# A change to a kernel

A Trainium2 kernel in raw Bass. Each change is traced through the code before it is run; then its result is given, and at the end why.

## The inputs

From the reference program:

~~~python
kernel_name = 'mk_perceiver_d2_seqx_r8_da69f1'
~~~

The reference program's inputs, by name, type and shape:

~~~text
x: float32 [2, 128, 128]
ctx_1024: float32 [2, 2048, 128]
mask_Bx1xSxS2_ff0: float32 [2, 1, 128, 2048]
L0_xattn_wq: float32 [128, 16, 8]
L0_xattn_wk: float32 [128, 16, 8]
L0_xattn_wv: float32 [128, 16, 8]
L0_xattn_wo: float32 [16, 8, 128]
L0_attn_W_dq: float32 [64, 128]
L0_attn_W_uq: float32 [128, 64]
L0_attn_W_dkv: float32 [64, 128]
L0_attn_W_uk: float32 [128, 64]
L0_attn_W_uv: float32 [128, 64]
L0_attn_W_o: float32 [128, 128]
L0_ffn_W: float32 [8, 128, 128]
L0_ffn_b: float32 [8, 128]
L0_ffn_logits: float32 [8]
L0_ffn_u: float32 [8]
L1_xattn_Wq: float32 [128, 128]
L1_xattn_Wk: float32 [128, 128]
L1_xattn_Wv: float32 [128, 128]
L1_xattn_Wo: float32 [128, 128]
L1_xattn_bo: float32 [128]
L1_attn_attn_w: float32 [384, 128]
L1_attn_attn_b: float32 [384]
L1_attn_out_w: float32 [128, 128]
L1_attn_out_b: float32 [128]
L1_ffn_router_weight: float32 [16, 128]
L1_ffn_e_bias: float32 [16]
L1_ffn_gate_w: float32 [16, 64, 128]
L1_ffn_up_w: float32 [16, 64, 128]
L1_ffn_down_w: float32 [16, 128, 64]
L1_ffn_sh_gate_w: float32 [128, 128]
L1_ffn_sh_up_w: float32 [128, 128]
L1_ffn_sh_down_w: float32 [128, 128]
~~~

## The kernel

This version passes the check below. Parts that the changes do not touch are left out, as marked.

~~~python
from contextlib import ExitStack
import numpy as np
import concourse.bass as bass
from concourse import mybir
F32 = mybir.dt.float32
BF16 = mybir.dt.bfloat16
U16 = mybir.dt.uint16
U32 = mybir.dt.uint32
I32 = mybir.dt.int32
ALU = mybir.AluOpType
ACT = mybir.ActivationFunctionType
AX = mybir.AxisListType
P = 128
B = 2
H = 16
HD = P // H
SK = 2048
NP = H // 2
NN = NP * B
# ... lines 20 to 27 left out
HOFF = 64
# ... lines 29 to 32 left out
NORMS = ("n0", "n1a", "n1b", "n2a", "n2b", "n3a", "n3b", "n4a", "n4b", "n5")
HALVES = dict(n1a=(0,), n1b=(1,), n2a=(0,), n2b=(1,), n3a=(0,), n3b=(1,), n4a=(0,), n4b=(1,))
# ... lines 35 to 44 left out
SCALE = float(HD) ** -0.5
# ... lines 46 to 52 left out
PK_B = dict(w_oT=0, w_uv=128, w_uk=192, wk1=256, wv1=384, wq1=512, wo1=640, aq=768, ak=896, av=1024,
            aoT=1152, router=1280, hsel=1296, qsel=1300, sel_o=1304, bq=1432, bk=1433,
# ... lines 55 to 61 left out
PK_M = dict(gate=0, up=1152, down=2304)
PK_M_W = 3456
K1_BANK = (0, 1, 2, 3)
S_BANK = ((0, 1, 2, 3), (4, 5, 6, 7))
# ... lines 66 to 72 stand in the diff
FOLDS = (0, 1, 2)
RING_BANK = (4, 5, 6)
def ring_slots():
    slots = {}
    for l in range(2):
        last = [(l, "q", 0)]
        for n in range(NN):
            for k in range(4):
                if k == 3 and n + 1 < NN:
                    last.append((l, "q", n + 1))
                last += [(l, "b", n, 2 * k), (l, "b", n, 2 * k + 1)]
                if k == 1 and n in FOLDS and l == 0:
# ... lines 85 to 91 stand in the diff
        first = len(slots)
        slots.update({key: (first + i, RING_BANK[i % 3]) for i, key in enumerate(last)})
    return slots
SLOT = ring_slots()
def perceiver_kernel(nc, packA, packB, packC, packR, packM, ffnW, ffnb, mask, ctxT, selq_d, selk_d, rep_d, cm_d, out):
    with ExitStack() as ctx:
# ... lines 98 to 100 left out
        def S(name):
            if name not in sems:
                sems[name] = ctx.enter_context(nc.semaphore(name))
            return sems[name]
# ... lines 105 to 122 left out
        q_rows = sb("q_rows", [P, NP, B * P], BF16)
# ... lines 124 to 130 left out
        o_all = sb("o_all", [P, NP, P])
        o_rec = sb("o_rec", [P, P])
        oT = sb("oT", [P, B * P])
        x = wA[:, 0:B * P].rearrange("p (b d) -> p b d", b=B)
        st = sb("st", [P, B, 6])
        mv = sb("mv", [P, B, 2])
        ve = sb("ve", [P, B])
        mhalf = sb("mhalf", [P, B])
        y0 = sb("y0", [P, B])
        yt = sb("yt", [P, B])
        rstd = sb("rstd", [P, B])
        xn = sb("xn", [P, B, P])
# ... lines 143 to 145 left out
        kexp = halves[:, :, 0:4 * P].rearrange("p b (j k) -> p b j k", j=4)
# ... lines 147 to 152 left out
        k_s = sb("k_s", [P, B, P])
        bq_s = sb("bq_s", [P, 1])
# ... lines 155 to 161 left out
        xo, ol_sb = att[:, 0, :], attT
# ... lines 163 to 168 left out
        gum = sb("gum", [1, 64])
        gidx = sb("gidx", [1, 8], U32)
        wsel = sb("wsel", [P, P])
        bsel = sb("bsel", [P, P])
        biases = sb("biases", [P, 3, P])
# ... lines 174 to 199 left out
        def B_(k, w=P):
            return wB[:, PK_B[k]:PK_B[k] + w]
# ... lines 202 to 207 left out
        sel_o = B_("sel_o", 128)
        WK = [A_("wk0"), B_("wk1")]
        WV = [A_("wv0"), B_("wv1")]
        WQ = [A_("wq0"), B_("wq1")]
        WO = [A_("wo0"), B_("wo1")]
        o_sums, l_sums = bank[:, 6, 2 * P:3 * P], bank[:, 6, 3 * P:4 * P]
        x_out = bank[:, 6, P:2 * P]
        def norms(ph):
            return NORMS.index(ph) + 1
        def turns(ph):
            return sum(p not in ("n1a", "n4a") for p in NORMS[:NORMS.index(ph) + 1])
        def rows_of(ph, b):
            return sum(len(HALVES.get(p, (0, 1))) for p in NORMS[:NORMS.index(ph)]) + HALVES.get(ph, (0, 1)).index(b) + 1
        def span(ph):
            bs = HALVES.get(ph, (0, 1))
            return slice(bs[0], bs[-1] + 1)
        def slot_no(*key):
            return SLOT[key][0] + 1
# ... lines 226 to 243 left out
        def _(sp):
# ... lines 245 to 254 left out
            def store_k(l, b, half):
                sp.wait_ge(S("k_low"), 8 * l + 4 * b + 2 * half + 2)
                t = half * SK // 2
                for kp in range(PARTS):
                    first = K_BASE[kp] // HD
                    dst = kscr[l, b, first:first + K_TIMES[kp], :, :, t:t + SK // 2].rearrange("s h d t -> (h d) s t")
                    src = kparts[:, kp, b * SK + t:b * SK + t + SK // 2].unsqueeze(1)
                    sp.dma_start(dst, src.to_broadcast([P, K_TIMES[kp], SK // 2])).then_inc(S(f"k_stored{b}"), 16)
# ... lines 263 to 265 left out
            def cross_k(l, n):
                if n % NP == (l == 0 and n < NP):
                    sp.wait_ge(S(f"k_stored{n // NP}"), 16 * STORES * (l + 1))
                if l or n >= U:
                    g = NN * l + n - U
                    sp.wait_ge(S("slot_full"), slot_no(g // NN, "b", g % NN, 7))
                load_k(l, n % NP, n // NP, n % U)
# ... lines 273 to 285 left out
            sp.dma_start(biases[:, :, :].rearrange("p k d -> p (k d)"),
                         packR[0:1, PK_R["bo1"]:PK_R["bo1"] + 3 * P].to_broadcast([P, 3 * P])).then_inc(S("in_bias"), 16)
            for n in range(8, NN):
# ... lines 289 to 292 left out
            sp.wait_ge(S("idx"), 1)
            idx = sp.value_load(gidx[0:1, 0:1], min_val=0, max_val=7)
            sp.dma_start(wsel[:, :], ffnW[bass.ds(idx, 1), :, :]).then_inc(S("in_sel"), 16)
            sp.dma_start(bsel[:, :], ffnb[bass.ds(idx, 1), :].to_broadcast([P, P])).then_inc(S("in_sel"), 16)
# ... lines 297 to 303 left out
            for n in range(8, NN):
# ... lines 305 to 309 left out
        def _(pool):
# ... lines 311 to 314 left out
            def norm(ph):
                r = span(ph)
                pool.wait_ge(S("norm_var"), norms(ph))
                pool.tensor_tensor(y0[:, r], ve[:, r], mhalf[:, r], ALU.pow).then_inc(S("norm_y0"), 1)
            def clear_v(b):
                pool.wait_ge(S("pv_done"), 4 * NP * (b + 1))
                pool.memset(v32[:, b, :, :], 0.0).then_inc(S("v32_zero"), 1)
                pool.wait_ge(S("v32_zero"), b + 1)
                pool.memset(v32[:, b, :, HD:HD + 1], 1.0).then_inc(S("v32_ones"), 1)
            def expand_q(l, b):
# ... lines 325 to 339 stand in the diff
                    .then_inc(S("v_biased"), 1)
            def prep_k(l, c):
                pool.wait_ge(S("k_mid"), 4 * l + c + 1)
                cols = slice(c * 512, (c + 1) * 512)
                pool.tensor_tensor(kparts[:, 2, cols], k_rest[c][:, :], kparts[:, 1, cols], ALU.subtract) \
                    .then_inc(S("k_low"), 1)
            def split_q():
                q = slice(P, 2 * P)
                pool.wait_ge(S("q_full"), 2)
                pool.tensor_tensor(q_rest[:, q], q_rest[:, q], q_parts[:, 0, q], ALU.subtract).then_inc(S("q_pool"), 1)
# ... lines 350 to 352 left out
                pool.tensor_tensor(q_parts[:, 2, q], q_rest[:, q], q_parts[:, 1, q], ALU.subtract) \
                    .then_inc(S("q_split2"), 1)
            def split_k(l, i):
                cols = slice((4 + i) * 512, (5 + i) * 512)
# ... lines 357 to 363 left out
                pool.tensor_tensor(k_rest[i][:, :], s_sb[:, i, :], kparts[:, 0, cols], ALU.subtract) \
# ... lines 365 to 368 left out
                pool.tensor_tensor(kparts[:, 2, cols], k_rest[i][:, :], kparts[:, 1, cols], ALU.subtract) \
                    .then_inc(S("k_low"), 1)
            def cross(l):
                g0 = NN * l
                for i in range(4 - K_LATE[l]):
                    split_k(l, i)
                for n in range(NN):
# ... lines 376 to 378 left out
                    if g >= 2:
                        pool.wait_ge(S("slot_full"), slot_no((g - 2) // NN, "q", (g - 2) % NN))
                    pool.tensor_copy(m3[:, :, HR], negm[n % 2][:, :]).then_inc(S("m_high"), 1)
                    pool.wait_ge(S("m_high"), g + 1)
                    pool.tensor_tensor(m3[:, :, HR + 1], negm[n % 2][:, :], m3[:, :, HR], ALU.subtract) \
                        .then_inc(S("m_rows"), 1)
                    if n < K_LATE[l]:
# ... lines 386 to 397 stand in the diff
            pool.tensor_copy(ident_b[:, :], ident).then_inc(S("idents"), 1)
            for c in range(4):
                prep_k(0, c)
            pool.wait_ge(S("m_zero"), 2)
            cross(0)
            for c in range(4):
                prep_k(1, c)
# ... lines 405 to 416 left out
            for f in range(2):
                pool.wait_ge(S("f_inner"), f + 1)
                pool.wait_ge(S("f_weight"), 1)
                pool.tensor_tensor(f_h[:, f, :], f_h[:, f, :], f_c[:, f, :], ALU.mult).then_inc(S("f_scaled"), 1)
        @block.scalar
        def _(act):
# ... lines 423 to 425 left out
            def link(ins):
                chain[0] += 1
                ins.then_inc(S("act_link"), 1)
                act.wait_ge(S("act_link"), chain[0])
            def copy(dst, src, scale=1.0):
                return act.activation(dst, src, ACT.Copy, scale=scale)
            def prep_k(l, c):
                act.wait_ge(S("k_proj"), 4 * l + c + 1)
                if l and c == 0:
                    act.wait_ge(S("k_stored0"), 16 * STORES)
                copy(kparts[:, 0, c * 512:(c + 1) * 512], bank[:, k_bank(l, c), :]).then_inc(S("k_high"), 1)
# ... lines 437 to 447 left out
            def half_q(l, b, src):
                if l:
                    act.wait_ge(S("bq_s"), 1)
                    return act.activation(q_s[:, b, :], src, ACT.Identity, bias=bq_s[:, :], scale=SCALE)
                return copy(q_s[:, b, :], src, SCALE)
            def half_k(l, b, src):
                if l:
                    return act.activation(k_s[:, b, :], src, ACT.Identity, bias=B_("bk", 1))
                return copy(k_s[:, b, :], src)
# ... lines 457 to 459 left out
            def query(l):
                act.wait_ge(S("q_proj"), l + 1)
                copy(q_parts[:, 0, :], bank[:, 1, 0:256], SCALE).then_inc(S("q_high"), 1)
# ... lines 463 to 466 left out
            def cross(l):
                g0 = NN * l
                def put_qe(n):
                    act.wait_ge(S("slot_full"), slot_no(l, "q", n))
                    copy(q_exp[n % 2][:, :], slot_bank(l, "q", n)[:, 0:P]).then_inc(S("slot_free"), 1)
                def take_o(first, end):
                    act.wait_ge(S("pv_done"), 4 * (g0 + end))
                    if first >= NP:
                        act.wait_ge(S("slot_full"), slot_no(l, "sums", 0))
                    elif l:
                        act.wait_ge(S("o_summed"), l)
                    a, w = first % NP, end - first
                    copy(o_all[:, a:a + w, :], bank[:, 7, first % 4 * P:(first % 4 + w) * P]
                         .rearrange("p (u q) -> p u q", q=P)).then_inc(S("o_taken"), 1)
                def take_sums():
                    act.wait_ge(S("slot_full"), slot_no(l, "sums", 0))
                    if l:
                        act.wait_ge(S("o_first"), l)
                    copy(ol_sb[:, :], slot_bank(l, "sums", 0)[:, 0:2 * P]).then_inc(S("slot_free"), 1)
                def exp_unit(n, j):
                    act.wait_ge(S("slot_full"), slot_no(l, "b", n, j))
                    if j % 2 == 0 and 4 * (g0 + n) + j // 2 >= 2:
                        act.wait_ge(S("pv_done"), 4 * (g0 + n) + j // 2 - 1)
                    act.activation(probs[:, j % 4, :], slot_bank(l, "b", n, j), ACT.Exp).then_inc(S("slot_free"), 1)
                def take_x(n):
                    act.wait_ge(S("slot_full"), slot_no(l, "x", n))
# ... lines 493 to 503 stand in the diff
                    last.then_inc(S("slot_free"), 1)
                def take_pieces(n):
                    act.wait_ge(S("slot_full"), slot_no(l, "piece", n))
                    copy(q_rows[:, n:n + 2, P:2 * P], slot_bank(l, "piece", n)[:, 0:2 * P]
                         .rearrange("p (i q) -> p i q", i=2)).then_inc(S("slot_free"), 1)
                def take_fold(n):
                    act.wait_ge(S("slot_full"), slot_no(l, "fold", n))
# ... lines 511 to 514 left out
                        last = copy(w_g[:, :], made[:, 2 * P:3 * P])
                    elif n == 1:
                        copy(k_effT[:, :], made[0:64, 0:P])
                        last = copy(wv_eff[:, :], made[:, P:2 * P])
# ... lines 519 to 525 stand in the diff
                        prep_v(0, 4 + i)
                else:
                    act.wait_ge(S("q_proj"), 3)
                    copy(q_parts[:, 0, P:2 * P], x_out, SCALE).then_inc(S("q_full"), 1)
                    copy(q_rest[:, P:2 * P], x_out, SCALE).then_inc(S("q_full"), 1)
# ... lines 531 to 533 left out
                for n in range(NN):
                    for j in range(8):
                        if j == 6 and n + 1 < NN:
                            put_qe(n + 1)
                        exp_unit(n, j)
                        if j == 1 and n in TAKES:
                            take_o(*TAKES[n])
                        if j == 3 and n in FOLDS and l == 0:
# ... lines 542 to 548 stand in the diff
                        if l == 0 and (n, j) in k1_after:
                            prep_k(1, k1_after[n, j])
                take_o(NN - 1, NN)
            def self_attention(l):
                def exp_fill(b):
                    act.wait_ge(S("s_neg"), 2 * l + b + 1)
                    act.activation(e_fill[:, b, :].rearrange("p (g j) -> p g j", g=4),
                                   s_max_of(b), ACT.Exp,
                                   bias=B_("fill", 1)).then_inc(S("e_fill"), 1)
# ... lines 558 to 567 left out
                half_k(l, 1, bank[:, 4, 0:P]).then_inc(S("k_s"), 1)
# ... lines 569 to 589 left out
            link(act.activation(gum[:, 0:8], R_("u", 8), ACT.Ln))
            act.activation(gum[:, 8:16], gum[:, 0:8], ACT.Ln, scale=-1.0).then_inc(S("gum_ln"), 1)
            act.wait_ge(S("gum_shift"), 1)
            act.activation(gum[:, 24:32], gum[:, 16:24], ACT.Exp).then_inc(S("gum_exp"), 1)
            act.wait_ge(S("gum_sum"), 1)
            act.activation(gum[:, 33:34], gum[:, 32:33], ACT.Ln).then_inc(S("gum_lse"), 1)
            act.wait_ge(S("gum_lse"), 1)
            act.activation(gum[:, 62:63], gum[:, 33:34], ACT.Exp, scale=-1.0)
            for c in range(3):
                prep_k(0, c)
            norm("n0")
            prep_k(0, 3)
# ... lines 602 to 635 left out
            copy(q_parts[:, 0, 0:P], bank[:, 1, 0:P], SCALE).then_inc(S("q_high"), 1)
# ... lines 637 to 659 left out
        def _(dve):
            chain = [0]
            def link(ins):
                chain[0] += 1
                ins.then_inc(S("dve_link"), 1)
                dve.wait_ge(S("dve_link"), chain[0])
# ... lines 666 to 674 left out
            def stats(b):
                link(V.bn_stats(st[:, b, :], x[:, b, :]))
                link(V.bn_aggr(mv[:, b, :], st[:, b, :]))
            def variance(ph):
                r = span(ph)
                V.tensor_scalar(ve[:, r], mv[:, r, 1], EPS, None, ALU.add).then_inc(S("norm_var"), 1)
            def rows(ph):
                bs, r = HALVES.get(ph, (0, 1)), span(ph)
                dve.wait_ge(S("norm_y0"), norms(ph))
                for b in bs:
                    last = V.scalar_tensor_tensor(yt[:, b:b + 1], y0[:, b:b + 1], ve[:, b:b + 1], y0[:, b:b + 1],
                                                  ALU.mult, ALU.mult)
                link(last)
                link(V.scalar_tensor_tensor(rstd[:, r], yt[:, r], -3.0, y0[:, r], ALU.add, ALU.mult))
                for b in bs:
                    V.tensor_scalar(xn[:, b, :], x[:, b, :], mv[:, b, 0:1], rstd[:, b:b + 1],
                                    ALU.subtract, ALU.mult).then_inc(S("norm_xn"), 1)
            def norm(ph, before=None):
                for b in range(B):
                    last = V.bn_stats(st[:, b, :], x[:, b, :])
                link(last)
                for b in range(B):
                    last = V.bn_aggr(mv[:, b, :], st[:, b, :])
                link(last)
                variance(ph)
                if before:
                    before()
                rows(ph)
# ... lines 703 to 723 stand in the diff
                dve.wait_ge(S("k_high"), k + 1)
                V.tensor_tensor(k_rest[c][:, :], bank[:, k_bank(l, c), :], kparts[:, 0, cols], ALU.subtract) \
                    .then_inc(S("k_rest1"), 1)
                if l or c < 2:
                    dve.wait_ge(S("k_rest1"), k + 1)
                    V.tensor_copy(kparts[:, 1, cols], k_rest[c][:, :]).then_inc(S("k_mid"), 1)
            def query(l):
                q = slice(0, P if l else 2 * P)
                dve.wait_ge(S("q_high"), l + 1)
                link(V.scalar_tensor_tensor(q_rest[:, q], bank[:, 1, q], SCALE, q_parts[:, 0, q],
                                            ALU.mult, ALU.subtract))
# ... lines 735 to 747 stand in the diff
                              bank[:, Q_BANK[k], :].rearrange("p (i q) -> p i q", i=2)).then_inc(S("q_rows2"), 1)
            def cross(l):
                g0 = NN * l
                def maxima(n, w):
                    dve.wait_ge(S("a_done"), 4 * (g0 + n) + w + 1)
                    V.tensor_reduce(mx[n % 2][:, w, :], bank[:, 2 * (w % 2):2 * (w % 2) + 2, :], AX.X, ALU.max) \
                        .then_inc(S("max_done"), 1)
                def negate(n):
                    dve.wait_ge(S("max_done"), 4 * (g0 + n + 1))
# ... lines 757 to 762 left out
                    V.tensor_copy(q_rows[:, 4:8, 0:P].rearrange("p (g i) q -> p g i q", g=2),
                                  bank[:, 4:6, 0:2 * P].rearrange("p g (i q) -> p g i q", i=2)).then_inc(S("q_rows2"), 1)
                for w in range(4):
                    maxima(0, w)
# ... lines 767 to 801 stand in the diff
                        dve.wait_ge(S("sa_done"), 2 * l + b + 1)
                    if l == 0 and b == 0 and i == 0:
                        dve.wait_ge(S("neg_zero"), 1)
                    last = V.tensor_reduce(s_max_of(b)[:, 2 * i:2 * i + 2, :],
                                           bank[:, S_BANK[b][2 * i]:S_BANK[b][2 * i] + 2, :].rearrange("p g (j k) -> p g j k", j=4),
                                           AX.X, ALU.max, negate=True)
                    if l and i:
                        link(last)
                        last = V.tensor_scalar(s_max_of(b), s_max_of(b), B_("nfill", 1), None, ALU.min)
                    if i:
                        last.then_inc(S("s_neg"), 1)
                def finish(b):
                    if l:
# ... lines 815 to 818 left out
                        link(V.tensor_tensor(o_fill[:, b, :, :], suf,
                                             e_fill[:, b, :].unsqueeze(2).to_broadcast([P, H, VW]), ALU.mult))
                    dve.wait_ge(S("o_back"), 2 * l + b + 1)
                    o = bank[:, BACK_BANK[b], :].rearrange("p (h w) -> p h w", w=VP)
                    if l:
                        link(V.tensor_tensor(o_fill[:, b, :, :], o_fill[:, b, :, :], o[:, :, 0:VW], ALU.add))
                        o = o_fill[:, b, :, :]
                    link(V.reciprocal(s_rec[:, b, :], o[:, :, HD]))
                    V.tensor_tensor(att[:, b, :].rearrange("p (h d) -> p h d", h=H), o[:, :, 0:HD],
                                    s_rec[:, b, :].unsqueeze(2).to_broadcast([P, H, HD]), ALU.mult) \
# ... lines 829 to 833 left out
                stats(1)
                variance(ph)
                rows(ph)
                s_max(0, 1)
                expand_k(l, 1)
# ... lines 839 to 842 left out
                if within:
                    dve.wait_ge(S("norm_xn"), rows_of(ph, 1))
# ... lines 845 to 849 left out
                if l == 0:
                    link(V.tensor_tensor(x[:, 0, :], att[:, 0, :], x[:, 0, :], ALU.add))
                    stats(0)
                    variance("n2a")
                finish(1)
                dve.wait_ge(S("att"), 2 * l + 2)
                if l == 0:
                    rows("n2a")
                    link(V.tensor_tensor(x[:, 1, :], att[:, 1, :], x[:, 1, :], ALU.add))
                    stats(1)
                    variance("n2b")
                else:
                    for b in range(B):
                        dve.wait_ge(S("att_out"), b + 1)
                        link(V.tensor_tensor(x[:, b, :], bank[:, PV_BANK[b], 0:P], x[:, b, :], ALU.add))
                        stats(b)
            dve.wait_ge(S("in_R"), 16)
            link(V.tensor_reduce(gum[:, 34:35], R_("logits", 8), AX.X, ALU.max))
            V.tensor_scalar(gum[:, 16:24], R_("logits", 8), gum[:, 34:35], None, ALU.subtract) \
                .then_inc(S("gum_shift"), 1)
            def gum_sum():
                dve.wait_ge(S("gum_exp"), 1)
                V.tensor_reduce(gum[:, 32:33], gum[:, 24:32], AX.X, ALU.add).then_inc(S("gum_sum"), 1)
            dve.wait_ge(S("in_A"), 16)
            norm("n0", gum_sum)
            for c in range(4):
                prep_k(0, c)
            query(0)
            dve.wait_ge(S("in_mask0"), 16)
            V.tensor_scalar(s_sb[:, 4:8, :].rearrange("p w n -> p (w n)"), mask_s[:, 0, :], 0.0, None, ALU.not_equal,
                            ALU.add, accum_out=flag_f[:, 0:1])
            dve.wait_ge(S("in_mask1"), 16)
            V.tensor_scalar(probs[:, 2:4, :].rearrange("p w n -> p (w n)"), mask_s[:, 1, 0:SK // 2], 0.0, None,
                            ALU.not_equal, ALU.add, accum_out=flag_f[:, 3:4])
# ... lines 884 to 890 left out
            def add_bias(bias, ready):
                ready()
                link(V.tensor_tensor(x[:, :, :], x[:, :, :], bias.unsqueeze(1).to_broadcast([P, B, P]), ALU.add))
            self_attention(0)
            def add_choice(ph, b):
                dve.wait_ge(S("norm_xn"), rows_of(ph, b))
                link(V.tensor_tensor(x[:, b, :], x[:, b, :], bsel[:, :], ALU.add))
            def add_ff(b):
                dve.wait_ge(S("ff_out"), b + 1)
                link(V.tensor_tensor(x[:, b, :], bank[:, (1, 4)[b], 0:P], x[:, b, :], ALU.add))
                stats(b)
                variance(("n3a", "n3b")[b])
# ... lines 903 to 905 left out
            rows("n2b")
            add_choice("n2b", 1)
            rows("n3a")
            add_ff(1)
            query(1)
            rows("n3b")
            dve.wait_ge(S("norm_xn"), rows_of("n3b", 1))
            cross(1)
            self_attention(1, lambda: add_bias(biases[:, 2, :], lambda: None))
            variance("n5")
            rows("n5")
            dve.wait_ge(S("r_exp"), 1)
            link(V.tensor_scalar(r_e[:, :, :], r_e[:, :, :], 1.0, None, ALU.add))
            link(V.reciprocal(r_sc[:, :, :], r_e[:, :, :]))
            V.tensor_tensor(r_scb[:, :, :], r_sc[:, :, :],
                            bank[:, 1, 64:64 + E].unsqueeze(1).to_broadcast([P, B, E]), ALU.add).then_inc(S("r_biased"), 1)
            dve.wait_ge(S("r_biased"), 1)
            g4 = r_scb[:, :, :].rearrange("p b (g k) -> p (b g) k", k=4)
            V.tensor_tensor(r_six[:, :, 0:3], g4[:, :, 0:3], g4[:, :, 1:4], ALU.add)
            V.tensor_tensor(r_six[:, :, 3:5], g4[:, :, 0:2], g4[:, :, 2:4], ALU.add)
            link(V.tensor_tensor(r_six[:, :, 5:6], g4[:, :, 0:1], g4[:, :, 3:4], ALU.add))
# ... lines 927 to 949 left out
            link(V.tensor_scalar(r_sum[:, :], r_sum[:, :], 1e-20, None, ALU.add))
            link(V.reciprocal(r_sum[:, :], r_sum[:, :]))
            link(V.scalar_tensor_tensor(comb[:, :, :], r_sum[:, :].unsqueeze(2).to_broadcast([P, B, E]), ROUTED_SCALE,
                                        r_mr2[:, :, :], ALU.mult, ALU.mult))
            link(V.tensor_copy(comb_parts[:, :, 0, :], comb[:, :, :]))
            link(V.tensor_tensor(comb_rest[:, :, :], comb[:, :, :], comb_parts[:, :, 0, :], ALU.subtract))
            link(V.tensor_copy(comb_parts[:, :, 1, :], comb_rest[:, :, :]))
            V.tensor_tensor(comb_parts[:, :, 2, :], comb_rest[:, :, :], comb_parts[:, :, 1, :], ALU.subtract) \
                .then_inc(S("comb"), 1)
            for f in range(FB1):
                dve.wait_ge(S("f_silu"), f + 1)
                V.tensor_tensor(f_h[:, f, :], f_t[:, f, :], bank[:, f_bank(f), 256:512], ALU.mult) \
                    .then_inc(S("f_inner"), 1)
            for f in range(2, FB):
                dve.wait_ge(S("f_inner"), f + 1)
                dve.wait_ge(S("rep_done"), f // 2 + 1)
                V.tensor_tensor(f_h[:, f, :], f_h[:, f, :],
                                bank[:, r_bank(f // 2), f % 2 * 256:(f % 2 + 1) * 256], ALU.mult).then_inc(S("f_scaled2"), 1)
            for b in range(B):
                dve.wait_ge(S("down_done"), 1)
                V.tensor_tensor(x[:, b, :], bank[:, b, 0:P], x[:, b, :], ALU.add).then_inc(S("y_ready"), 1)
        @block.tensor
        def _(pe):
# ... lines 973 to 978 left out
            def prep_k(l, c):
                if l == 0:
                    pe.wait_ge(S(f"in_ctx{c // 2}"), 16)
                mm(bank[:, k_bank(l, c), :], WK[l], ctxT_s[:, c * 512:(c + 1) * 512]).then_inc(S("k_proj"), 1)
# ... lines 983 to 988 left out
            def early_k(l, i):
# ... lines 990 to 993 left out
                elif i >= 2:
# ... lines 995 to 1005 left out
            def transpose_xn(ph):
                keep_clock(*KEEP_NORM[ph])
                for b in range(B):
                    pe.wait_ge(S("norm_xn"), rows_of(ph, b))
                    last = T.transpose(bank[:, 0, b * P:(b + 1) * P], xn[:, b, :], ident)
# ... lines 1011 to 1014 left out
            def group(g):
                return slice(32 * g, 32 * g + 32)
            def mask(b, t, groups):
                for c in range(4):
                    for g in groups:
                        mm(bank[group(c), S_BANK[b][g], :].rearrange("p (j k) -> p j k", j=4),
                           ident_b[group(g), group(g)], cm[group(g), t, c, :].unsqueeze(1).to_broadcast([32, 4, P]),
                           stop=False)
            def weights_self(l):
                return (B_("aq"), B_("ak"), B_("av")) if l else (w_g[:, :], wk_eff[:, :], wv_eff[:, :])
# ... lines 1025 to 1029 left out
            def half_turn(ph, out_):
                b = HALVES[ph][0]
                pe.wait_ge(S("norm_xn"), rows_of(ph, b))
                T.transpose(out_, xn[:, b, :], ident).then_inc(S("norm_xnTp"), 1)
# ... lines 1034 to 1036 left out
            def half_place():
                for i in range(2):
                    for s in range(PARTS):
                        for g in range(4):
                            r = slice(32 * g, 32 * g + 32)
# ... lines 1042 to 1045 left out
            def place_pieces(p):
                pe.wait_ge(S("slot_free"), slot_no(1, "piece", p) - 3)
                if p == 0:
                    pe.wait_ge(S("q_split2"), 1)
                r = slice(p // 2 * 32, p // 2 * 32 + 32)
# ... lines 1051 to 1056 left out
            def place_q():
                for i in range(2):
                    for s in range(PARTS):
                        for g in range(4):
                            r = slice(32 * g, 32 * g + 32)
# ... lines 1062 to 1065 left out
            def cross(l, masked):
                g0 = NN * l
                def slot_ready(*key):
                    if slot_no(*key) > slot_no(l, "q", 0) + 2:
                        pe.wait_ge(S("slot_free"), slot_no(*key) - 3)
                def make_x(n):
                    wq, wk, wv = weights_self(l)
                    out_ = slot_bank(l, "x", n)[:, 0:P]
                    slot_ready(l, "x", n)
# ... lines 1075 to 1087 stand in the diff
                    last.then_inc(S("slot_full"), 1)
                def fold(n):
                    out_ = slot_bank(0, "fold", n)
                    slot_ready(0, "fold", n)
                    if n == 0:
                        pe.wait_ge(S("in_C"), 32)
                        mm(out_[0:64, 0:P], B_("w_uv", 64), B_("w_oT"))
                        mm(out_[:, P:2 * P], C_("w_uqT"), C_("w_dq"))
                        last = mm(out_[:, 2 * P:3 * P], C_("w_dq"), C_("w_uqT"))
                    elif n == 1:
                        pe.wait_ge(S("slot_free"), slot_no(0, "fold", 0))
                        mm(out_[0:64, 0:P], B_("w_uk", 64), w_gT[:, :])
                        last = mm(out_[:, P:2 * P], C_("w_dkv"), v_eff[:, :])
                    else:
                        pe.wait_ge(S("slot_free"), slot_no(0, "fold", 1))
                        last = mm(out_[:, 0:P], C_("w_dkv"), k_effT[:, :])
                    last.then_inc(S("slot_full"), 1)
                def put_exp(n):
# ... lines 1106 to 1109 left out
                    mm(out_, ident_b[:, :], q_rows[:, n % NP, (n // NP) * P:(n // NP + 1) * P], start=False) \
                        .then_inc(S("slot_full"), 1)
                def a_ready(n, w):
                    if g0 + n == 0:
                        pe.wait_ge(S("k_first"), w + 1)
                    elif w == 0:
                        pe.wait_ge(S(f"k_loaded{n % U}"), K_LOADS * 16 * ((g0 + n) // U + (n % U > 0)))
                    if 4 * (g0 + n) + w >= 2:
                        pe.wait_ge(S("max_done"), 4 * (g0 + n) + w - 1)
                def a_head(n, w, a):
                    rows, keys = slice(a * HOFF, (a + 1) * HOFF), slice(w * 512, (w + 1) * 512)
                    o = bank[:, 2 * (w % 2) + a, :]
                    last = mm(o, q_rows[rows, n % NP, (n // NP) * P:(n // NP + 1) * P], kpair[n % U][rows, keys],
                              stop=not masked)
                    if masked:
                        last = mm(o, ident, mask_s[:, n // NP, keys], start=False)
                    return last
                def b_unit(n, j):
                    k, a = j // 2, j % 2
                    rows = slice(a * HOFF, (a + 1) * HOFF)
                    if j == 0:
                        pe.wait_ge(S("slot_free"), slot_no(l, "q", n))
# ... lines 1132 to 1134 left out
                    for t in range(4):
                        c = 4 * k + t
                        o = slot_bank(l, "b", n, j)[:, t * P:(t + 1) * P]
                        last = mm(o, kpair[n % U][rows, c * P:(c + 1) * P], q_exp[n % 2][rows, :], stop=not masked)
                        if masked:
                            last = mm(o, mask_s[:, n // NP, c * P:(c + 1) * P], ident, start=False)
                    last.then_inc(S("slot_full"), 1)
                def pv_group(n, k):
                    if k == 0 and g0 + n and (n == 0 or n in TAKES):
                        pe.wait_ge(S("o_taken"), takes(l, n))
                    pe.wait_ge(S("slot_free"), slot_no(l, "b", n, 2 * k + 1))
                    for t in range(4):
                        for a in range(2):
                            row = (2 * a + t % 2) * 32
                            last = mm(bank[row:row + VW, 7, n % 4 * P:(n % 4 + 1) * P], v_all[l][:, n // NP, 4 * k + t, n % NP * 2 + a, :],
# ... lines 1150 to 1152 left out
                def sums(b):
                    out_ = bank[:, 6, 2 * P:4 * P] if b else slot_bank(l, "sums", 0)[:, 0:2 * P]
                    if b == 0:
                        slot_ready(l, "sums", 0)
                    if l == 0:
                        pe.wait_ge(S("in_B"), 16)
                    pe.wait_ge(S("o_taken"), N_TAKES * (l + 1) if b else takes(l, NP))
                    for i in range(2):
                        for half in range(2):
                            c = (2 * i + half) * 32
                            for g in range(4):
                                last = mm(out_[group(g), i * P:(i + 1) * P], sel_o[:, c:c + 32], o_all[:, 4 * half + g, :],
                                          start=(half == 0), stop=(half == 1))
                    last.then_inc(S("o_summed" if b else "slot_full"), 1)
                def ahead(n, k):
                    if n == 0:
                        return [[(1, 2)], [(1, 3)], [(2, 0)], [(2, 1), (2, 2)]][k]
# ... lines 1170 to 1176 stand in the diff
                        pe.wait_ge(S("k_staged"), 7)
                    a_ready(n, w)
                    a_head(n, w, 0)
                    a_head(n, w, 1).then_inc(S("a_done"), 1)
# ... lines 1181 to 1188 left out
                    elif l == 0 and i == 1:
                        pe.wait_ge(S("q_rows2"), 2)
                        prep_v(0, 4)
                    elif l == 0 and i == 2:
                        early_k(0, 1)
                    elif l == 0 and i == 3:
                        prep_v(0, 5)
                        early_k(0, 2)
                    elif l == 0 and i == 4:
                        prep_v(0, 6)
                        early_k(0, 3)
                    elif l == 0 and i == 5:
# ... lines 1201 to 1211 left out
                for n in range(NN):
                    for k in range(4):
                        if k == 3 and n + 1 < NN:
# ... lines 1215 to 1218 left out
                            a_head(an, aw, 1)
                            a_head(an, aw, 0).then_inc(S("a_done"), 1)
                        b_unit(n, 2 * k + 1)
                        if k == 1 and n in FOLDS and l == 0:
# ... lines 1223 to 1235 stand in the diff
                        elif n:
                            pv_group(n - 1, 3)
                pv_group(NN - 1, 3)
                pe.wait_ge(S("max_done"), g0 * 4 + 4 * NN)
# ... lines 1240 to 1243 left out
                sums(1)
            def self_attention(l):
                wq, wk, wv = weights_self(l)
                ph = ("n1b", "n4b")[l]
                def scores(b):
                    if b:
                        pe.wait_ge(S("q_s"), l + 1)
                    pe.wait_ge(S("kexp"), 2 * l + b + 1)
                    for g in range(4):
                        last = mm(bank[:, S_BANK[b][g], :], q_s[group(g), b, :],
                                  kexp[group(g), b, :, :].rearrange("p j k -> p (j k)"), start=False)
# ... lines 1255 to 1266 left out
                def turned(b, groups):
                    if b:
                        pe.wait_ge(S("k_s"), l + 1)
                    pe.wait_ge(S("qexp"), 2 * l + b + 1)
                    for g in groups:
                        mm(bank[:, S_BANK[b][g], :], k_s[group(g), b, :],
                           qexp[group(g), b, :, :].rearrange("p j q -> p (j q)"), start=False, stop=False)
                def subtract(b):
# ... lines 1275 to 1278 left out
                def values(b, g):
                    if g == 0:
                        if l:
                            pe.wait_ge(S("v_biased"), b + 1)
                        elif b:
# ... lines 1284 to 1296 left out
                pe.wait_ge(S("o_div"), l + 1)
                mm(bank[:, 5, 0:P], oT[:, P:2 * P], WO[l]).then_inc(S("o_out"), 1)
# ... lines 1299 to 1303 left out
                pe.wait_ge(S("norm_xn"), rows_of(ph, 1))
                T.transpose(bank[:, 4, P:2 * P], xn[:, 1, :], ident).then_inc(S("norm_xnTp"), 1)
# ... lines 1306 to 1311 left out
                pe.wait_ge(S("k_s"), l + 1)
# ... lines 1313 to 1322 left out
                subtract(0)
# ... lines 1324 to 1328 left out
                subtract(1)
# ... lines 1330 to 1332 left out
                if l:
                    pe.wait_ge(S("v_biased"), 2)
                    w = H * VW
                    for b in range(B):
                        last = mm(bank[:, SUF_BANK, b * w:(b + 1) * w].rearrange("p (h c) -> p h c", c=VW),
                                  B_("upper"), v32[:, b, :, 0:VW])
# ... lines 1339 to 1344 left out
                else:
                    keep_clock(7, 4)
                    for b in range(B):
# ... lines 1348 to 1351 left out
                        mm(bank[:, PV_BANK[b], 0:P], attT[:, b * P:(b + 1) * P], B_("aoT")).then_inc(S("att_out"), 1)
# ... lines 1353 to 1356 left out
            for c in range(3):
                prep_k(0, c)
# ... lines 1359 to 1467 left out
def constants():
# ... lines 1469 to 1487 left out
    hsel = np.zeros((P, 4), np.float32)
# ... lines 1489 to 1503 left out
def by_tile(w):
    rows = [16 * (g + 4 * half) + i for g in range(4) for half in range(2) for i in range(16)]
    return w[rows]
def kernel(**inp):
# ... lines 1508 to 1510 left out
    cm, fill, upper, selq, selk, kone, sel_o, hsel, qsel, rep = constants()
# ... lines 1512 to 1518 left out
    bq, bk, bv = (ab[:, i].reshape(P) for i in range(3))
# ... lines 1520 to 1543 left out
~~~

## The check

Each version is built for the chip and then run in the instruction-level simulator with its race detector on. The run must end, and the outputs must be finite and agree with the reference within bounds. A version can fail by a data race, a semaphore race, a deadlock, NaN or inf, wrong values, a read of memory that it has not written, or a refusal by the build. The simulator fills memory that was never written with NaN and refuses most reads of bytes that still belong to an earlier tile.

## Change 1, to the kernel above

~~~diff
--- before.py
+++ after.py
@@ -66,7 +66,7 @@
 PV_BANK = (0, 4)
 BACK_BANK = (1, 5)
 SUF_BANK = 2
-X_UNIT = (9, 11, 12, 13, 14)
+X_UNIT = (9, 12, 13, 14, 15)
 TAKES = {4: (0, 4), 8: (4, 8), 12: (8, 12), 15: (12, 15)}
 N_TAKES = len(TAKES) + 1
 PIECES = (0, 2, 4, 6)
@@ -85,7 +85,7 @@
                     last.append((l, "fold", n))
                 if k == 1 and n in PIECES and l == 1:
                     last.append((l, "piece", n))
-                if k == 1 and n == NP:
+                if k == 2 and n == NP:
                     last.append((l, "sums", 0))
                 if k == 1 and n in X_UNIT:
                     last.append((l, "x", n))
@@ -325,15 +325,20 @@
                 if b:
                     pool.wait_ge(S("q_s"), l + 1)
                 else:
-                    pool.wait_ge(S("slot_free"), slot_no(l, "x", 12))
+                    pool.wait_ge(S("slot_free"), slot_no(l, "x", 13))
                 pool.tensor_tensor(qexp[:, b, :, :], q_s[:, b, :].unsqueeze(1).to_broadcast([P, 4, P]),
                                    B_("hsel", 4).unsqueeze(2).to_broadcast([P, 4, P]), ALU.mult) \
                     .then_inc(S("qexp"), 1)
+            def expand_first_k(l):
+                pool.wait_ge(S("slot_free"), slot_no(l, "x", 14))
+                pool.tensor_tensor(kexp[:, 0, :, :], k_s[:, 0, :].unsqueeze(1).to_broadcast([P, 4, P]),
+                                   B_("hsel", 4).unsqueeze(2).to_broadcast([P, 4, P]), ALU.mult) \
+                    .then_inc(S("kexp"), 1)
             def bias_v(b):
                 if b:
                     pool.wait_ge(S("v32"), 2)
                 else:
-                    pool.wait_ge(S("slot_free"), slot_no(1, "x", 14))
+                    pool.wait_ge(S("slot_free"), slot_no(1, "x", 15))
                 pool.wait_ge(S("in_bias"), 16)
                 v = v32[:, b, :, 0:HD]
                 pool.tensor_tensor(v, v, biases[:, 1, :].rearrange("p (h d) -> p h d", h=H), ALU.add) \
@@ -386,12 +391,17 @@
                         split_k(l, 4 - K_LATE[l] + n)
                     if l == 0 and n == 5:
                         pool.memset(s_neg[:, :, :], 0.0).then_inc(S("neg_zero"), 1)
-                    if l == 0 and n == 9:
+                    if n == 9:
+                        pool.wait_ge(S("o_rec"), 2 * l + 1)
+                        pool.tensor_tensor(oT[:, 0:P], ol_sb[:, 0:P], o_rec[:, :], ALU.mult).then_inc(S("o_first"), 1)
+                    if l == 0 and n == 10:
                         clear_v(0)
-                    if n == 10:
+                    if n == 11:
                         norm(("n1a", "n4a")[l])
                     if n == 14:
                         expand_q(l, 0)
+                    if n == 15:
+                        expand_first_k(l)
             pool.wait_ge(S("mhalf"), 1)
             norm("n0")
             pool.wait_ge(S("in_A"), 16)
@@ -493,11 +503,11 @@
                     src = slot_bank(l, "x", n)[:, 0:P]
                     if n == 9:
                         last = copy(xo[:, :], src)
-                    elif n == 11:
+                    elif n == 12:
                         last = copy(xnT[:, 0:P], src, -0.5)
-                    elif n == 12:
+                    elif n == 13:
                         last = half_q(l, 0, src)
-                    elif n == 13:
+                    elif n == 14:
                         last = half_k(l, 0, src)
                     else:
                         last = half_v(l, 0, src)
@@ -519,7 +529,7 @@
                     else:
                         last = copy(wk_eff[:, :], made[:, 0:P])
                     last.then_inc(S("slot_free"), 1)
-                k1_after = {(14, 7): 0, (15, 2): 1, (15, 4): 2, (15, 6): 3}
+                k1_after = {(14, 6): 0, (15, 0): 1, (15, 2): 2, (15, 4): 3}
                 if l == 0:
                     for i in range(4):
                         stage_k(0, i)
@@ -542,7 +552,7 @@
                             take_fold(n)
                         if j == 3 and n in PIECES and l == 1:
                             take_pieces(n)
-                        if j == 3 and n == NP:
+                        if j == 5 and n == NP:
                             take_sums()
                         if j == 3 and n in X_UNIT:
                             take_x(n)
@@ -703,21 +713,15 @@
             def add_out(l, b, src):
                 link(V.tensor_tensor(x[:, b, :], src, x[:, b, :], ALU.add))
             def expand_k(l, b):
-                if b:
-                    dve.wait_ge(S("k_s"), l + 1)
-                else:
-                    dve.wait_ge(S("slot_free"), slot_no(l, "x", 13))
+                dve.wait_ge(S("k_s"), l + 1)
                 V.tensor_tensor(kexp[:, b, :, :], k_s[:, b, :].unsqueeze(1).to_broadcast([P, 4, P]),
                                 B_("hsel", 4).unsqueeze(2).to_broadcast([P, 4, P]), ALU.mult).then_inc(S("kexp"), 1)
-            def divide(l, b):
-                if b:
-                    dve.wait_ge(S("o_summed"), l + 1)
-                else:
-                    dve.wait_ge(S("slot_free"), slot_no(l, "sums", 0))
-                V.reciprocal(o_rec[:, :], l_sums if b else ol_sb[:, P:2 * P]).then_inc(S("o_rec"), 1)
-                dve.wait_ge(S("o_rec"), B * l + b + 1)
-                V.tensor_tensor(oT[:, b * P:(b + 1) * P], o_sums if b else ol_sb[:, 0:P], o_rec[:, :], ALU.mult) \
-                    .then_inc(S("o_div" if b else "o_first"), 1)
+            def divide(l):
+                dve.wait_ge(S("o_summed"), l + 1)
+                dve.wait_ge(S("o_first"), l + 1)
+                V.reciprocal(o_rec[:, :], l_sums).then_inc(S("o_rec"), 1)
+                dve.wait_ge(S("o_rec"), 2 * l + 2)
+                V.tensor_tensor(oT[:, P:2 * P], o_sums, o_rec[:, :], ALU.mult).then_inc(S("o_div"), 1)
             def prep_k(l, c):
                 k = 4 * l + c
                 cols = slice(c * 512, (c + 1) * 512)
@@ -735,13 +739,21 @@
                 link(V.tensor_copy(q_parts[:, 1, q], q_rest[:, q]))
                 V.tensor_tensor(q_parts[:, 2, q], q_rest[:, q], q_parts[:, 1, q], ALU.subtract) \
                     .then_inc(S("q_split"), 1)
-            def choose():
-                dve.wait_ge(S("gum_lse"), 1)
-                link(V.tensor_scalar(gum[:, 36:44], gum[:, 16:24], gum[:, 33:34], None, ALU.subtract))
-                dve.wait_ge(S("gum_ln"), 1)
-                link(V.tensor_tensor(gum[:, 44:52], gum[:, 36:44], gum[:, 8:16], ALU.subtract))
-                link(V.max(gum[:, 52:60], gum[:, 44:52]))
-                V.max_index(gidx[:, :], gum[:, 52:60], gum[:, 44:52]).then_inc(S("idx"), 1)
+            def choose(step):
+                if step == 0:
+                    dve.wait_ge(S("gum_lse"), 1)
+                    V.tensor_scalar(gum[:, 36:44], gum[:, 16:24], gum[:, 33:34], None, ALU.subtract) \
+                        .then_inc(S("choice"), 1)
+                elif step == 1:
+                    dve.wait_ge(S("gum_ln"), 1)
+                    dve.wait_ge(S("choice"), 1)
+                    V.tensor_tensor(gum[:, 44:52], gum[:, 36:44], gum[:, 8:16], ALU.subtract).then_inc(S("choice"), 1)
+                elif step == 2:
+                    dve.wait_ge(S("choice"), 2)
+                    V.max(gum[:, 52:60], gum[:, 44:52]).then_inc(S("choice"), 1)
+                else:
+                    dve.wait_ge(S("choice"), 3)
+                    V.max_index(gidx[:, :], gum[:, 52:60], gum[:, 44:52]).then_inc(S("idx"), 1)
             def put_rows(l, k):
                 dve.wait_ge(S("q_placed"), l + 1)
                 V.tensor_copy(q_rows[:, 2 * k:2 * k + 2, :],
@@ -767,35 +779,60 @@
                 negate(0)
                 for w in range(3):
                     maxima(1, w)
+                steps = 6 * l
+                xr = slice(0, 1)
+                def between(n, w):
+                    if l == 0 and n == 2:
+                        choose(w)
+                    elif l == 0 and (n, w) == (3, 0):
+                        choose(3)
+                    elif l and (n, w) == (4, 0):
+                        dve.wait_ge(S("in_bias"), 16)
+                        V.tensor_tensor(x[:, :, :], x[:, :, :],
+                                        biases[:, 0, :].unsqueeze(1).to_broadcast([P, B, P]), ALU.add).then_inc(S("x_step"), 1)
+                    elif l and (n, w) == (4, 1):
+                        V.tensor_scalar(bq_s[:, :], B_("bq", 1), SCALE, None, ALU.mult).then_inc(S("bq_s"), 1)
+                    elif (n, w) == (NP, 2):
+                        dve.wait_ge(S("slot_free"), slot_no(l, "sums", 0))
+                        V.reciprocal(o_rec[:, :], ol_sb[:, P:2 * P]).then_inc(S("o_rec"), 1)
+                    elif (n, w) == (9, 2):
+                        dve.wait_ge(S("slot_free"), slot_no(l, "x", n))
+                        if l:
+                            dve.wait_ge(S("x_step"), steps)
+                        V.tensor_tensor(x[:, 0, :], xo[:, :], x[:, 0, :], ALU.add).then_inc(S("x_step"), 1)
+                    elif (n, w) == (10, 0):
+                        dve.wait_ge(S("x_step"), steps + 1)
+                        V.bn_stats(st[:, 0, :], x[:, 0, :]).then_inc(S("x_step"), 1)
+                    elif (n, w) == (10, 1):
+                        dve.wait_ge(S("x_step"), steps + 2)
+                        V.bn_aggr(mv[:, 0, :], st[:, 0, :]).then_inc(S("x_step"), 1)
+                    elif (n, w) == (10, 2):
+                        dve.wait_ge(S("x_step"), steps + 3)
+                        variance(("n1a", "n4a")[l])
+                    elif (n, w) == (11, 0):
+                        dve.wait_ge(S("norm_y0"), norms(("n1a", "n4a")[l]))
+                        V.scalar_tensor_tensor(yt[:, xr], y0[:, xr], ve[:, xr], y0[:, xr], ALU.mult, ALU.mult) \
+                            .then_inc(S("x_step"), 1)
+                    elif (n, w) == (11, 1):
+                        dve.wait_ge(S("x_step"), steps + 4)
+                        V.scalar_tensor_tensor(rstd[:, xr], yt[:, xr], -3.0, y0[:, xr], ALU.add, ALU.mult) \
+                            .then_inc(S("x_step"), 1)
+                    elif (n, w) == (11, 2):
+                        dve.wait_ge(S("x_step"), steps + 5)
+                        V.tensor_scalar(xn[:, 0, :], x[:, 0, :], mv[:, 0, 0:1], rstd[:, 0:1],
+                                        ALU.subtract, ALU.mult).then_inc(S("norm_xn"), 1)
                 for n in range(NN):
                     if n + 1 < NN:
                         maxima(n + 1, 3)
                         negate(n + 1)
-                    elif l == 0:
-                        prep_k(1, 1)
-                        prep_k(1, 2)
-                    if l == 0 and n == 2:
-                        choose()
-                    if l and n == 4:
-                        add_bias(biases[:, 0, :], lambda: dve.wait_ge(S("in_bias"), 16))
-                        V.tensor_scalar(bq_s[:, :], B_("bq", 1), SCALE, None, ALU.mult).then_inc(S("bq_s"), 1)
-                    if n == 8:
-                        divide(l, 0)
-                    elif n == 9:
-                        dve.wait_ge(S("slot_free"), slot_no(l, "x", n))
-                        link(V.tensor_tensor(x[:, 0, :], xo[:, :], x[:, 0, :], ALU.add))
-                        stats(0)
-                        variance(("n1a", "n4a")[l])
-                    elif n == 10:
-                        rows(("n1a", "n4a")[l])
-                    elif n == 13:
-                        expand_k(l, 0)
-                    if n + 2 < NN:
-                        for w in range(3):
+                    if l == 0 and n + 2 >= NN:
+                        prep_k(1, 2 * (n + 2 - NN))
+                        prep_k(1, 2 * (n + 2 - NN) + 1)
+                    for w in range(3):
+                        if n + 2 < NN:
                             maxima(n + 2, w)
-                    elif l == 0:
-                        prep_k(1, 0 if n + 1 < NN else 3)
-                divide(l, 1)
+                        between(n, w)
+                divide(l)
             def self_attention(l, within=None):
                 def s_max(b, i):
                     if i == 0:
@@ -1075,13 +1112,13 @@
                     if n == 9:
                         pe.wait_ge(S("o_first"), l + 1)
                         last = mm(out_, oT[:, 0:P], WO[l])
-                    elif n == 11:
+                    elif n == 12:
                         pe.wait_ge(S("norm_xn"), rows_of(("n1a", "n4a")[l], 0))
                         last = T.transpose(out_, xn[:, 0, :], ident)
-                    elif n == 12:
-                        pe.wait_ge(S("slot_free"), slot_no(l, "x", 11))
+                    elif n == 13:
+                        pe.wait_ge(S("slot_free"), slot_no(l, "x", 12))
                         last = mm(out_, wq, xnT[:, 0:P])
-                    elif n == 13:
+                    elif n == 14:
                         last = mm(out_, wk, xnT[:, 0:P])
                     else:
                         last = mm(out_, xnT[:, 0:P], wv)
@@ -1170,7 +1207,7 @@
                     if k == 0:
                         return [(n + 1, 3)] if n + 1 < NN else []
                     return [(n + 2, k - 1)] if n + 2 < NN else []
-                k1_at = {(14, 3): 0, (15, 0): 1, (15, 1): 2, (15, 2): 3}
+                k1_at = {(14, 2): 0, (14, 3): 1, (15, 0): 2, (15, 1): 3}
                 pe.wait_ge(S("q_rows"), 2 + l)
                 for i, (n, w) in enumerate([(0, 0), (0, 1), (0, 2), (0, 3), (1, 0), (1, 1)]):
                     if l and i == 1:
@@ -1223,13 +1260,12 @@
                             fold(n)
                         if k == 1 and n in PIECES and l == 1:
                             place_pieces(n)
-                        if k == 1 and n == NP:
+                        if k == 2 and n == NP:
                             sums(0)
                         if k == 1 and n in X_UNIT:
                             make_x(n)
                         if l == 0 and (n, k) in k1_at:
-                            if n + 1 < NN:
-                                pe.wait_ge(S("max_done"), 4 * NN)
+                            pe.wait_ge(S("max_done"), 4 * NN - (k1_at[n, k] < 2))
                             prep_k(1, k1_at[n, k])
                         if k:
                             pv_group(n, k - 1)
~~~

### Trace

1. Hunks, in order.
- `X_UNIT` becomes (9, 12, 13, 14, 15), and the `sums` slot moves from k=1 to k=2 of unit 8.
- Pool: `expand_q(l,0)` waits for x13. New `expand_first_k` writes `kexp[:,0]` after x14. `bias_v(0)` waits for x15.
- Pool `cross`: n=9 makes `oT[:,0:P]` and increments `o_first`; `clear_v(0)` moves to n=10, the norm to n=11, first-k expansion to n=15.
- ACT: `take_x` is renumbered, `k1_after` moves earlier, `take_sums` moves to j=5.
- DVE: `expand_k` keeps only the `k_s` wait, `divide` only the b=1 half. `choose` is split by `choice`. `between` spreads the norm over `x_step`. `prep_k(1,·)` is regrouped.
- PE: `make_x` is renumbered, `k1_at` moves earlier with `max_done` thresholds 63/64, `sums(0)` moves to k=2.

2. Ring order. Unit 8 now lists b4, b5, sums, q9, b6, b7. PE runs `sums(0)` after `b_unit(n, 2*k+1)` at k=2. ACT runs `take_sums` after `exp_unit(8,5)`, then `put_qe(9)` at j=6. For units 12 to 15, x follows b3, and ACT takes it after `exp_unit(n,3)`. All three orders agree. The slot total is unchanged, so b(15,7) keeps its number and the final waits keep their meaning.

3. Can `sums(0)` block? It needs `o_taken` at `takes(l, NP)`, fed by `take_o(4,8)` at ACT (8, j=1). That needs `pv_done` 4*(g0+8), whose last group PE issues at n=8, k=0. PE reaches k=2 afterwards, so the wait can be met.

4. The o_rec / o_first loop. DVE (8,2) follows `maxima(10,2)`, whose heads PE issues at (8,3). PE passes `put_exp(9)` there because pool releases `m_rows` for 9 before its n=9 block. DVE then waits for the sums slot (ACT, 8, j=5) and brings `o_rec` to 2l+1. Pool multiplies, `o_first` becomes l+1, and PE (9,1) continues in `make_x(9)`. No cycle appears.
Counts: `o_rec` is 1 and 2 in l=0, 3 and 4 in l=1. `divide` waits 2l+2 and pool 2l+1, both exact. Overwriting `o_rec` in `divide` is closed by `dve.wait_ge(S("o_first"), l + 1)`. In l=1 ACT rewrites `ol_sb` only after `o_first` >= 1, and pool's increment covers DVE's reciprocal read because pool waited for `o_rec`.

5. Are the new pool operands legal? `ol_sb`, `o_rec`, `oT`, `k_s`, `kexp` and the hsel constants are all SBUF; `ol_sb` is `attT`, filled by an ACT copy out of PSUM. GpSimd touches no PSUM here. `divide` keeps one PSUM input per instruction, `o_sums` or `l_sums`.

6. `x_step`, l=0: (9,2) gives 1; (10,0) waits 1 and gives 2; (10,1) waits 2 and gives 3; (10,2) waits 3. (11,0) gives 4; (11,1) waits 4 and gives 5; (11,2) waits 5.
l=1, `steps`=6: is 6 reachable? The count stands at 5 and the bias add at (4,0) makes it 6. (9,2) waits 6 and gives 7; waits 7, 8, 9 follow; (11,0) gives 10, (11,1) waits 10 and gives 11, (11,2) waits 11. The Trainium skill's VectorE page warns that a DRAIN does not make a same-engine read-after-write safe; each such read here has its own wait. At (11,0), `ve` is covered through pool: `norm_y0` follows `norm_var`.

7. Norm cycle. Pool n=11 publishes `m_rows` for 11 and then waits for `norm_var`, from DVE (10,2). That follows `maxima(12,2)`, whose heads are at PE (10,3), where `put_exp(11)` needs from pool only the rows already published. DVE (11,0) then finds `norm_y0`. DVE (11,2) follows `maxima(13,2)`, heads at PE (11,3); PE needs `norm_xn` at (12,1), later. It is met. Counts of `norm_var` and `norm_xn` per phase are unchanged.

8. `choose`: steps 0, 1, 2 run at n=2, w=0..2, and step 3 at (3,0). Waits 1, 2, 3 on `choice` match three increments. `gum[:,16:24]` is ordered through `gum_lse`, because ACT waited for `gum_shift` first. SP still waits for `idx`.

9. K banks. At PE (14,2), does any later A head write banks 0 to 3? `ahead(14,0)` is (15,3), and n+2 is out of range afterwards, so none. c=0,1 use banks 0 and 1, last read by `maxima(15,2)`, increment 63; the threshold is 64-1=63. c=2,3 use banks 2 and 3, read by `maxima(15,3)`, increment 64; the threshold is 64. Exact, and no bank is shared in the overlap.
ACT reads c=0 at (14,6), c=1 at (15,0), c=2 at (15,2), c=3 at (15,4), each after PE's matching point.
DVE indices: n=14 gives chunks 0,1 and n=15 gives 2,3. At n=14 DVE waits for `k_high` 6, reached at ACT (15,0). That needs `put_exp(15)`, so `m_rows` for 15; `negate(15)` already stands before `prep_k` in DVE order. Pool at n=14 waits only for x13, freed at ACT (13,3). No cycle. `k_stored0` is awaited by ACT before `k_high` 5, so `kparts` is safe for both chunks.

10. The x chain: x12 is the transpose into `xnT`, x13 q with the wait for x12, x14 k, x15 v. `expand_q` waits for x13, where q is copied. `expand_first_k` waits for x14, where k is copied. `bias_v(0)` waits for x15. In l=0, `values(0)` reads v without a printed wait of its own; `pv_group(15,3)` waited for b(15,7), which ACT frees after x15. `clear_v(0)` at n=10 waits for `pv_done` 32 and has no dependency on ACT's unit 15.

11. `kexp` now has two incrementers, pool for b=0 and DVE for b=1. Could DVE's arrive first and let `scores(0)` through? `expand_k(l,1)` stands after `s_max(0,1)`. `s_max(b,0)` waits for `sa_done` 2l+b+1, which follows `scores(0)`, which waited for pool's increment. The call `s_max(0,0)` itself lies in left-out lines; `s_max(0,1)` completes the same batch's reduction and carries `s_neg`, so an earlier i=0 call fits the printed structure. Pool's l=1 increment follows x14 of l=1, long after `scores(1)` of l=0. The order holds on that reading.
`scores(0)` also reads `q_s[:,0]` with no own wait: `kexp` implies x14, which implies x13.

12. `halves` is declared in left-out lines. The `kexp[:,0]` write has moved later, from DVE n=13 to pool n=15, and its first reader still waits for `kexp`. No printed line conflicts. Two new semaphore names, `choice` and `x_step`, are a small growth; the total cannot be formed.

13. Weighing: every count, slot order and blocking loop that can be followed closes. The riskiest new access is pool's `kexp[:,0]` write sharing a semaphore with DVE's; `dve.wait_ge(S("sa_done"), 2 * l + b + 1)` closes it. The forecast is that this version will pass.

Verdict before the run: it passes the check (chance of passing: 84 in 100).

### Result

The version passed the check. It also gave the right result on a Trainium2 chip.

## Why change 1 passed

A near version produced NaN or inf:

~~~text
NonfiniteError: o_rec has 1 nonfinite elements, 0.006103515625%
~~~

From that version to this one:

~~~diff
--- before.py
+++ after.py
@@ -1261,6 +1261,6 @@
                         if k == 1 and n in PIECES and l == 1:
                             place_pieces(n)
-                            if k == 2 and n == NP:
-                                sums(0)
+                        if k == 2 and n == NP:
+                            sums(0)
                         if k == 1 and n in X_UNIT:
                             make_x(n)
~~~

The easiest place to break is the ring slot for the sums. `ring_slots` now lists it at `if k == 2 and n == NP:` and ACT takes it at `if j == 5 and n == NP:`, so PE must fill it at the same turn, by `if k == 2 and n == NP:` followed by `sums(0)`. All three give b4, b5, sums, q9.

In the near version that test was nested under `if k == 1 and n in PIECES and l == 1:`, where k cannot be 2, so `sums(0)` never ran. `slot_full` only counts, so the next fill, q9, likely met the wait in `take_sums`. ACT then copied a ring bank that still held b(8,3), three slots earlier, into `ol_sb`. `V.reciprocal(o_rec[:, :], ol_sb[:, P:2 * P])` inverted those values, and one likely was zero: one of 128 x 128 = 16384 elements is the message's 0.0061 %. The message names only `o_rec`; the path to it is read from the code. The rule comes from the code: a counting semaphore does not say which producer raised it.

In this version PE, ACT and `SLOT` agree again. The spread norm holds too: its steps that read an earlier DVE step wait for an `x_step` value, 1 to 5 in l=0 and 6 to 11 in l=1, except (11,0), whose read of `ve` is covered by the wait for `norm_y0`.

The trace in hindsight. The forecast was right. Step 2 decided it: it set PE's `sums(0)`, ACT's `take_sums` and the slot list side by side, the agreement that the near version lacked.

Step 9 is false in "Pool at n=14 waits only for x13": the same turn also waits for `slot_full` at the q slot of unit 12 and for `m_high` at g + 1. Both can be met, so its conclusion stands. Its counts 63, 64 and `k_high` 6 recount correctly.

Steps 10, 11 and 12 rested partly on left-out lines: `values(0)`, the `s_max(0, 0)` call and the `halves` declaration. The pass settles the doubt about `kexp` having two incrementers for the checker's run.

To carry over. When a slot in a counted ring moves to another turn, check that the slot list, the producer's call and the consumer's call sit at the same turn, and that the producer's condition is reachable under the `if` that encloses it. A skipped fill need not hang, since the next fill can raise the same count.
